# A change to a kernel

A Trainium2 kernel in raw Bass. Each change is traced through the code before it is run; then its result is given, and at the end why.

## The inputs

The reference program's inputs, by name, type and shape:

~~~text
x: float32 [100000, 128]
src: int32 [50000]
dst: int32 [50000]
edge_attr_32: float32 [50000, 32]
edge_type_8: int32 [50000]
L0_gnn_W: float32 [128, 128]
L0_gnn_b: float32 [128]
L1_gnn_weight: float32 [8, 128, 128]
L1_gnn_bias: float32 [128]
L2_gnn_W_enc1: float32 [128, 128]
L2_gnn_b_enc1: float32 [128]
L2_gnn_W_enc2: float32 [128, 64]
L2_gnn_b_enc2: float32 [64]
L2_gnn_W_dec1: float32 [64, 128]
L2_gnn_b_dec1: float32 [128]
L2_gnn_W_dec2: float32 [128, 128]
L2_gnn_b_dec2: float32 [128]
L3_gnn_W_fc: float32 [128, 128]
L3_gnn_W_attn: float32 [1, 288]
~~~

## The kernel

This version passes the check below. Parts that the changes do not touch are left out, as marked.

~~~python
import concourse.bass as bass
from concourse import mybir
from contextlib import ExitStack
F32 = mybir.dt.float32
F16 = mybir.dt.float16
I32 = mybir.dt.int32
ALU = mybir.AluOpType
ACT = mybir.ActivationFunctionType
AX = mybir.AxisListType
N, E, D, H2, DE, R = 100000, 50000, 128, 64, 32, 8
P = 128
EPS = 1e-5
BIG = 1e30
ROUND = 1.5 * 2 ** 23
K = 10
BR = P * K
NB = N // BR
PT = (N - NB * BR) // K
NC = (NB + 1) * K
SLOTS = 3
assert NB % SLOTS == 0 and PT * K + NB * BR == N
T = 392
LASTP = E // T
LASTN = E - LASTP * T
NPAIR = T // 2
RING = 7
UNROLL = 2 * RING
AHEAD = 4
# ... lines 29 to 35 stand in the diff
class Count:
    def __init__(self, sem, base):
        self.sem, self.base = sem, base
    def after(self, n):
        return self.base + n
def node_loop(eng, *stages):
    most = max(lag for _, lag in stages)
    peeled = (SLOTS + most + SLOTS - 1) // SLOTS
    def at(b):
        for fn, lag in stages:
            if 0 <= b - lag <= NB:
                fn((b - lag) // SLOTS, (b - lag) % SLOTS, PT if b - lag == NB else P)
    for b in range(peeled * SLOTS):
        at(b)
    with eng.Fori(peeled, NB // SLOTS) as r:
        for u in range(SLOTS):
            for fn, lag in stages:
                back = (lag - u + SLOTS - 1) // SLOTS if lag > u else 0
                fn(r - back if back else r, u - lag + back * SLOTS, P)
    for b in range(NB, NB + 1 + most):
        at(b)
class Pair:
    def __init__(self, r, u):
        while u >= UNROLL:
            r, u = r + 1, u - UNROLL
        while u < 0:
            r, u = r - 1, u + UNROLL
        self.r, self.u = r, u
        self.q = r * UNROLL + u
        self.n = r * (UNROLL // RING) + u // RING
        self.k, self.w = u % RING, u % 2
    def plus(self, d):
        return Pair(self.r, self.u + d)
def pair_loop(eng, *stages):
    def at(q):
        for fn, lag in stages:
            if 0 <= q - lag < NPAIR:
                fn(Pair(0, q - lag) if q - lag < UNROLL else Pair((q - lag) // UNROLL, (q - lag) % UNROLL))
    for q in range(UNROLL):
        at(q)
    with eng.Fori(1, NPAIR // UNROLL) as r:
        for u in range(UNROLL):
            for fn, lag in stages:
# ... lines 79 to 84 stand in the diff
        def sb(name, shape, dt=F32):
            return ctx.enter_context(nc.sbuf_tensor(name, shape, dt))
# ... lines 87 to 93 stand in the diff
                return Count(sem, base)
# ... lines 95 to 101 stand in the diff
        t_src = dram("t_src", (N, D))
        t_h1 = dram("t_h1", (N, D + 1))
        t_acc = dram("t_acc", (NR, D))
# ... lines 105 to 110 stand in the diff
        ident = sb("ident", [P, P])
        ones = sb("ones", [P, P])
# ... lines 113 to 116 left out
        zero = sb("zero", [P, 2 * D])
# ... lines 118 to 136 left out
        src_i = sb("src_i", [P, TX], I32)
# ... lines 138 to 140 left out
        dst_f = sb("dst_f", [P, TX])
        typ_f = sb("typ_f", [P, TX])
# ... lines 143 to 150 left out
        gidx = sb("gidx", [P, RING, 2], I32)
# ... lines 152 to 155 left out
        typr = sb("typr", [P, RING, 2])
# ... lines 157 to 167 left out
        ers = sb("ers", [P, 2, 4])
        esc = sb("esc", [P, 2, 4])
# ... lines 170 to 177 stand in the diff
        zero16 = sb("zero16", [P, P], F16)
        KD = K * D
        dense = sb("dense", [P, 15 * KD])
        def area(n):
            return dense[:, n * KD:(n + 1) * KD].rearrange("p (k f) -> p k f", k=K)
        xin = [area(i) for i in range(3)]
        ain = [area(3 + i) for i in range(3)]
        oa = [area(6 + i) for i in range(3)]
# ... lines 186 to 190 left out
        ob_h = tT
        dz = sb("dz", [P, SLOTS, K])
# ... lines 193 to 210 left out
        mv = sb("mv", [P, K, 2])
        var = sb("var", [P, K])
        std = sb("std", [P, K])
        rs = sb("rs", [P, K])
        sc = sb("sc", [P, SLOTS, K])
# ... lines 216 to 222 left out
        eas = [dense[:, i * EH * DE:(i + 1) * EH * DE].rearrange("p (t d) -> p t d", d=DE) for i in range(4)]
        prod = dense[:, 4 * EH * DE:5 * EH * DE].rearrange("p (t d) -> p t d", d=DE)
        se = sb("se", [P, T])
# ... lines 226 to 232 stand in the diff
        col = sb("col", [P, 12])
        keyend = sb("keyend", [P, T])
        cont = sb("cont", [P, T])
        closei = sb("closei", [P, 1], I32)
# ... lines 237 to 241 left out
        tick = ctx.enter_context(nc.semaphore("pool_tick"))
        phases = [0, 0, 0, 0, 0]
        block = ctx.enter_context(nc.Block())
        def end_phase(eng, who):
            phases[who] += 1
            eng.drain().then_inc(gate, 1)
            eng.wait_ge(gate, 5 * phases[who])
        SP, AC, VE, PE, PO = range(5)
        def rows_of(table, b, p):
# ... lines 251 to 273 stand in the diff
                   {"ld": slots(16), "lda": slots(32), "sto": slots(16)})
        A3 = phase("node", NPAIR, "ring bn mv var std rs nb h tr trc mm z dot e", {"gath": [0] * RING, "sto": [0] * RING})
        AE = phase("attributes", 1, "v", {"ld": [0] * 4})
        M3 = phase("softmax", 1, "v ready pe diff exp")
# ... lines 278 to 280 left out
        def edge_pool(gp, s, table, target, t_out, rows=None):
            def gath(p):
                gp.wait_ge(s["ring"].sem, s["ring"].after(p.q + 1))
                gp.sem_inc(tick, 1)
                for c in range(2):
                    gp.indirect_dma_start(rows[:, p.k, c, :], None, table,
                                          bass.IndirectOffsetOnAxis(ap=gidx[:, p.k, c:c + 1], axis=0)) \
                        .then_inc(s["gath"][p.k].sem, 16)
# ... lines 289 to 296 left out
                gp.wait_ge(s["tot"].sem, s["tot"].after(p.q + 1))
                gp.sem_inc(tick, 1)
                if needed(p.q):
                    gp.wait_ge(s["scat"].sem, s["scat"].after(p.q * 32))
# ... lines 301 to 303 left out
                                          t_out[:, p.k, c, :], None, compute_op=ALU.add).then_inc(s["scat"].sem, 16)
# ... lines 305 to 307 left out
                    gp.wait_ge(s["gath"][q % RING].sem, s["gath"][q % RING].after(32 * (q // RING + 1)))
            gp.wait_ge(s["scat"].sem, s["scat"].after(32 * NPAIR))
        def edge_vector(v, s, gi, key, more=None, early=None, between=None):
            def ring(p):
                if needed(p.q - RING + 1):
                    v.wait_ge(s["scat"].sem, s["scat"].after((p.q - RING + 1) * 32))
# ... lines 314 to 317 left out
                    .then_inc(s["ring"].sem, 1)
# ... lines 319 to 324 left out
                v.wait_ge(s["kt"].sem, s["kt"].after(p.q + 1))
                if needed(p.q - 1):
                    v.wait_ge(s["mm"].sem, s["mm"].after(p.q - 1))
# ... lines 328 to 349 left out
        def edge_tensor(pe, s, width, ready, rows, ring, prologue=None, ahead=None, between=None, after=None):
            def keys(p):
                pe.wait_ge(s["ring"].sem, s["ring"].after(p.q + 1))
# ... lines 353 to 357 left out
                i.then_inc(s["kt"].sem, 1)
# ... lines 359 to 370 left out
                    pe.wait_ge(s["tot"].sem, s["tot"].after(p.q - 1))
# ... lines 372 to 376 left out
                i.then_inc(s["mm"].sem, 1)
# ... lines 378 to 380 left out
        def run_pool(gp, s, ready, target, rows, z, total):
            def ends(p):
                gp.wait_ge(ready.sem, ready.after(p.q + 1))
                gp.sem_inc(tick, 1)
                for c in range(2):
                    gp.indirect_dma_start(target, bass.IndirectOffsetOnAxis(ap=sidx[:, p.k, c:c + 1], axis=0),
                                          rows[:, p.k, c, :], None, bounds_check=N - 1, oob_is_err=False) \
                        .then_inc(s["scat"][p.k].sem, 16)
            def close():
                for k in range(RING):
                    gp.wait_ge(s["scat"][k].sem, s["scat"][k].after(32 * NPAIR // RING))
                gp.wait_ge(z["total"].sem, z["total"].after(1))
                gp.sem_inc(tick, 1)
                gp.indirect_dma_start(target, bass.IndirectOffsetOnAxis(ap=closei[:, :], axis=0), total, None,
# ... lines 395 to 400 stand in the diff
                gp.sem_inc(tick, 1)
                for c in range(2):
# ... lines 403 to 412 stand in the diff
        def run_sums(v, s, p, totals, in0, in1):
            if needed(p.n):
                v.wait_ge(s["scat"][p.k].sem, s["scat"][p.k].after(p.n * 32))
            nc.vector.tensor_scalar(sidx[:, p.k, :], keyend[:, bass.ds(p.q * 2, 2)], 1.0, None, ALU.mult)
            if needed(p.q):
                v.wait_ge(s["second"].sem, s["second"].after(p.q))
            nc.vector.scalar_tensor_tensor(out=totals[:, p.k, 0, :], in0=totals[:, (p.k - 1) % RING, 1, :],
                                           scalar=cont[:, bass.ds(p.q * 2, 1)], in1=in0,
                                           op0=ALU.mult, op1=ALU.add).then_inc(s["first"].sem, 1)
            v.wait_ge(s["first"].sem, s["first"].after(p.q + 1))
            nc.vector.scalar_tensor_tensor(out=totals[:, p.k, 1, :], in0=totals[:, p.k, 0, :],
                                           scalar=cont[:, bass.ds(p.q * 2 + 1, 1)], in1=in1,
                                           op0=ALU.mult, op1=ALU.add).then_inc(s["second"].sem, 1)
        def run_close_vector(v, z, total, width):
            v.wait_ge(z["close"].sem, z["close"].after(1))
            nc.vector.tensor_copy(total, ps[:, SUMS:SUMS + width]).then_inc(z["total"].sem, 1)
        def run_close_tensor(pe, s, z, totals, width):
            pe.wait_ge(s["second"].sem, s["second"].after(NPAIR))
            nc.tensor.matmul(ps[:, SUMS:SUMS + width], share[:, :], totals[:, (NPAIR - 1) % RING, 1, :],
                             start=True, stop=True).then_inc(z["close"].sem, 1)
        def gathered(pe, s):
            def ready(p):
                pe.wait_ge(s["gath"][p.k].sem, s["gath"][p.k].after(p.n * 32 + 32))
# ... lines 436 to 438 left out
        def sums_out(a, s, p, t_out, width):
            if needed(p.q - RING + 1):
                a.wait_ge(s["scat"].sem, s["scat"].after((p.q - RING + 1) * 32))
            a.wait_ge(s["mm"].sem, s["mm"].after(p.q + 1))
            nc.scalar.activation(t_out[:, p.k, :, :], pair_of(SUMS + p.w * 512, width), ACT.Copy) \
                .then_inc(s["tot"].sem, 1)
        def edge_stats(v, s, p, tiles, meanwhile):
            if needed(p.q - 1):
                v.wait_ge(s["nb"].sem, s["nb"].after(p.q - 1))
            for j, t in enumerate(tiles):
                i = nc.vector.bn_stats(est[:, p.w, j, :], t)
            i.then_inc(s["bn"].sem, 1)
            v.wait_ge(s["bn"].sem, s["bn"].after(p.q + 1))
# ... lines 452 to 454 left out
            i.then_inc(s["mv"].sem, 1)
            v.wait_ge(s["mv"].sem, s["mv"].after(p.q + 1))
            nc.vector.tensor_scalar(evar[:, p.w, 0:len(tiles)], emv[:, p.w, 0:len(tiles), 1], EPS, None, ALU.add) \
                .then_inc(s["var"].sem, 1)
        def edge_scales(v, s, p, n):
            v.wait_ge(s["std"].sem, s["std"].after(p.q + 1))
            if needed(p.q - 1):
                v.wait_ge(s["h"].sem, s["h"].after(p.q - 1))
            nc.vector.reciprocal(ers[:, p.w, 0:n], estd[:, p.w, 0:n]).then_inc(s["rs"].sem, 1)
            v.wait_ge(s["rs"].sem, s["rs"].after(p.q + 1))
        def edge_bias(s, p, n, scale):
            nc.vector.scalar_tensor_tensor(out=enb[:, p.w, 0:n], in0=emv[:, p.w, 0:n, 0], scalar=-1.0,
                                           in1=scale[:, p.w, 0:n], op0=ALU.mult, op1=ALU.mult).then_inc(s["nb"].sem, 1)
        def edge_root(a, s, p, n):
            a.wait_ge(s["var"].sem, s["var"].after(p.q + 1))
            nc.scalar.activation(estd[:, p.w, 0:n], evar[:, p.w, 0:n], ACT.Sqrt).then_inc(s["std"].sem, 1)
        def edge_relu(a, s, p, pairs, scale):
            a.wait_ge(s["nb"].sem, s["nb"].after(p.q + 1))
# ... lines 473 to 478 left out
            i.then_inc(s["bn"].sem, 1)
            v.wait_ge(s["bn"].sem, s["bn"].after(b + 1))
# ... lines 481 to 484 left out
            i.then_inc(s["mv"].sem, 1)
            v.wait_ge(s["mv"].sem, s["mv"].after(b + 1))
            nc.vector.tensor_scalar(var[0:p, :], mv[0:p, :, 1], EPS, None, ALU.add).then_inc(s["var"].sem, 1)
        def rstd(v, s, b, p):
            v.wait_ge(s["std"].sem, s["std"].after(b + 1))
            nc.vector.reciprocal(rs[0:p, :], std[0:p, :]).then_inc(s["rs"].sem, 1)
            v.wait_ge(s["rs"].sem, s["rs"].after(b + 1))
# ... lines 492 to 496 left out
                                               op0=ALU.mult, op1=ALU.mult).then_inc(s["nb"].sem, 1)
            return body
        def root(a, s, b, p):
            a.wait_ge(s["var"].sem, s["var"].after(b + 1))
            nc.scalar.activation(std[0:p, :], var[0:p, :], ACT.Sqrt).then_inc(s["std"].sem, 1)
# ... lines 502 to 506 left out
        def ln_sync(sp, s, table):
            def load(r, u, p):
# ... lines 509 to 511 left out
                sp.dma_start(xin[u][0:p], rows_of(table, b, p)).then_inc(s["ld"][u].sem, 16)
            def store(r, u, p):
                b = r * SLOTS + u
                sp.wait_ge(s["h"].sem, s["h"].after(b + 1))
                sp.dma_start(rows_of(t_src, b, p), oa[u][0:p]).then_inc(s["sto"][u].sem, 16)
                sp.dma_start(rows_of(t_acc, b, p), oa[u][0:p]).then_inc(s["sto"][u].sem, 16)
# ... lines 518 to 521 left out
                sp.wait_ge(s["sto"][u].sem, s["sto"][u].after(per * len(range(u, NB + 1, SLOTS))))
# ... lines 523 to 525 left out
                v.wait_ge(s["ld"][u].sem, s["ld"][u].after(r * 16 + 16))
                stats(v, s, b, u, p, xin[u], d_src)
                rstd(v, s, b, p)
                nc.vector.tensor_tensor(sc[0:p, u, :], rs[0:p, :], dsl[0:p, u, :], ALU.mult).then_inc(s["sc"].sem, 1)
# ... lines 530 to 532 left out
                v.wait_ge(s["sc"].sem, s["sc"].after(b + 1))
                nc.vector.scalar_tensor_tensor(out=nbi[0:p, u, :], in0=mv[0:p, :, 0], scalar=-1.0, in1=sc[0:p, u, :],
                                               op0=ALU.mult, op1=ALU.mult).then_inc(s["nb"].sem, 1)
# ... lines 536 to 541 left out
                    a.wait_ge(s["sto"][u].sem, s["sto"][u].after(r * 32))
                a.wait_ge(s["nb"].sem, s["nb"].after(b + 1))
# ... lines 544 to 546 left out
        def _(sp):
            sp.dma_start(wn[:, :], w_l0).then_inc(S0["ld"].sem, 16)
            sp.dma_start(w1[:, :, :], w_l1.rearrange("r i o -> i r o")).then_inc(S0["ld"].sem, 16)
            sp.dma_start(we1s[:, :], we1).then_inc(S0["ld"].sem, 16)
            sp.dma_start(we2s[:, :], we2).then_inc(S0["ld"].sem, 16)
            for h in range(2):
                sp.dma_start(be2c[h * H2:(h + 1) * H2, :], be2.rearrange("(p a) -> p a", a=1)).then_inc(S0["ld"].sem, 16)
            sp.dma_start(wd2s[:, :], wd2).then_inc(S0["ld"].sem, 16)
            sp.dma_start(wfn[:, :], w_fc).then_inc(S0["ld"].sem, 16)
            sp.dma_start(acol[:, :], w_at[0, D + DE:2 * D + DE].rearrange("(p a) -> p a", a=1)).then_inc(S0["ld"].sem, 16)
# ... lines 557 to 559 left out
            for row_t, bias in ((b0b, b_l0), (b1b, b_l1), (bd2b, bd2)):
                sp.dma_start(row_t[:, :], bias.rearrange("(a n) -> a n", a=1).to_broadcast([P, D])).then_inc(S0["ld"].sem, 16)
            sp.dma_start(aeb[:, :], w_at[0:1, D:D + DE].to_broadcast([P, DE])).then_inc(S0["ld"].sem, 16)
            sp.wait_ge(S0["pad"].sem, S0["pad"].after(1))
            for h in range(2):
                sp.dma_start(wd1s[h * H2:(h + 1) * H2, h, :], wd1).then_inc(S0["ld"].sem, 16)
# ... lines 566 to 575 stand in the diff
            ln_sync(sp, A0, x)
            end_phase(sp, SP)
            for i in range(4):
                for lo, hi in ((0, 112), (112, LASTP)):
                    sp.dma_start(eas[i][lo:hi], ea[lo * T:hi * T, :].rearrange("(p t) d -> p t d", t=T)
                                 [:, i * EH:(i + 1) * EH, :]).then_inc(AE["ld"][i].sem, 16)
                n = min(max(LASTN - i * EH, 0), EH)
                if n:
# ... lines 584 to 594 stand in the diff
                sp.dma_start(ain[u][0:p], rows_of(t_acc, b, p)).then_inc(L0["lda"][u].sem, 16)
            def conv0_store(r, u, p):
                b = r * SLOTS + u
# ... lines 598 to 615 stand in the diff
                b = r * SLOTS + u
                if needed(b - SLOTS + 1):
                    sp.wait_ge(L2["add"].sem, L2["add"].after(b - SLOTS + 1))
                sp.dma_start(xin[u][0:p], rows_of(t_x, b, p)).then_inc(L2["ld"][u].sem, 16)
            def enc_sums(r, u, p):
# ... lines 621 to 627 stand in the diff
                sp.dma_start(rows_of(t_y, b, p), yout[u][0:p]).then_inc(L2["sto"][u].sem, 16)
            node_loop(sp, (enc_load, 0), (enc_sums, 1), (enc_store, 6))
# ... lines 630 to 673 left out
        def _(gp):
            gp.memset(ident[:, :], 0.0).then_inc(S0["made"].sem, 1)
            gp.memset(ones[:, :], 1.0).then_inc(S0["made"].sem, 1)
            gp.memset(earlier[:, :, :], 1.0).then_inc(S0["made"].sem, 1)
            gp.memset(zero[:, :], 0.0)
            gp.memset(zero16[:, :], 0.0)
# ... lines 680 to 685 stand in the diff
            gp.iota(spare[:, :], [[P, 2]], base=N, channel_multiplier=1, allow_small_or_imprecise_dtypes=True)
            gp.wait_ge(S0["made"].sem, S0["made"].after(3))
# ... lines 688 to 692 left out
            gp.wait_ge(S0["calc"].sem, S0["calc"].after(1))
            for f in (src_f, dst_f):
                i = gp.affine_select(out=f[:, 0:T], in_=f[:, 0:T], compare_op=ALU.is_ge, fill=float(N + LASTP), base=E - 1,
                                     pattern=[[-1, T]], channel_multiplier=-T)
            i.then_inc(S0["made"].sem, 1)
            end_phase(gp, PO)
# ... lines 699 to 718 stand in the diff
                b = r * SLOTS + u
                gp.wait_ge(L2["h"].sem, L2["h"].after(b + 1))
                gp.wait_ge(L2["lda"][u].sem, L2["lda"][u].after(r * 16 + 16))
# ... lines 722 to 733 stand in the diff
                b = r * SLOTS + u
                gp.wait_ge(L3["ld"][u].sem, L3["ld"][u].after(r * 16 + 16))
                gp.tensor_tensor(xin[u][0:p], xin[u][0:p], bd2b[0:p, :].rearrange("p (a f) -> p a f", a=1)
# ... lines 737 to 756 left out
        def softmax(v):
            n_v, turn = [0], [0]
# ... lines 759 to 843 left out
        def _(v):
# ... lines 845 to 867 left out
            def hot(pair):
# ... lines 869 to 913 left out
                    v.wait_ge(AE["v"].sem, AE["v"].after(4 * i + 4))
# ... lines 915 to 920 stand in the diff
                    nc.vector.tensor_tensor(cont[:, 1:T], dst_f[:, 1:T], dst_f[:, 0:T - 1], ALU.is_equal) \
                        .then_inc(C0["made"].sem, 1)
# ... lines 923 to 928 stand in the diff
            v.wait_ge(C0["turned"].sem, C0["turned"].after(1))
            nc.vector.tensor_scalar(share[:, :], ps[:, 0:P], dst_f[:, T - 1:T], None, ALU.is_equal) \
                .then_inc(C0["shared"].sem, 1)
            nc.vector.tensor_tensor(keyd[:, 0, 0:1], spare[:, 0:1], dst_f[:, T - 1:T], ALU.subtract)
            v.wait_ge(C0["shared"].sem, C0["shared"].after(1))
# ... lines 934 to 943 stand in the diff
                lo = j * NC // 2
                i = nc.vector.tensor_scalar(dis[1][:, lo:lo + NC // 2], ps[:, CNT + j * 512:CNT + j * 512 + NC // 2],
                                            1.0, None, ALU.add)
            i.then_inc(C0["v"].sem, 1)
            v.wait_ge(C0["root"].sem, C0["root"].after(1))
# ... lines 949 to 957 left out
            def conv0_rest(r, u, p):
# ... lines 959 to 964 left out
                v.wait_ge(L0["dz"].sem, L0["dz"].after(b + 1))
                v.wait_ge(L0["mm"].sem, L0["mm"].after(b + 1))
                for k in range(K):
                    i = nc.vector.scalar_tensor_tensor(out=oa[u][0:p, k, :], in0=ps[0:p, ZC + k * P:ZC + (k + 1) * P],
                                                       scalar=dz[0:p, u, k:k + 1], in1=b0b[0:p, :], op0=ALU.mult,
# ... lines 970 to 984 stand in the diff
                v.wait_ge(E1["txc"].sem, E1["txc"].after(p.q + 1))
                nc.vector.tensor_scalar(nsrc[:, bass.ds(p.q * 2, 2)], gn[:, p.k, :, D], 1.0, None, ALU.mult)
                for k in range(R):
# ... lines 988 to 995 stand in the diff
                    v.wait_ge(R2["second"].sem, R2["second"].after(p.q - RING + 1))
# ... lines 997 to 1003 stand in the diff
                edge_stats(v, E2, p, [g[:, p.k, c, :] for c in range(2)], e2_meanwhile)
            def e2_scales(p):
                edge_scales(v, E2, p, 2)
                nc.vector.tensor_tensor(esc[:, p.w, 0:2], ers[:, p.w, 0:2], enorm[:, p.w, :], ALU.mult) \
                    .then_inc(E2["sc"].sem, 1)
                v.wait_ge(E2["sc"].sem, E2["sc"].after(p.q + 1))
                edge_bias(E2, p, 2, esc)
            def e2_sums(p):
# ... lines 1012 to 1020 stand in the diff
                b = r * SLOTS + u
                if needed(b - SLOTS + 1):
                    v.wait_ge(L2["scal"].sem, L2["scal"].after(b - SLOTS + 1))
                v.wait_ge(L2["ld"][u].sem, L2["ld"][u].after(r * 16 + 16))
# ... lines 1025 to 1040 left out
            def enc_y(r, u, p):
# ... lines 1042 to 1048 left out
                nc.vector.tensor_tensor(yout[u][0:p], ps[0:p, 3072:3072 + K * H2].rearrange("p (k f) -> p k f", k=K),
                                        norm_of(u, p, H2, dz), ALU.mult).then_inc(L2["y"].sem, 1)
            node_loop(v, (enc_stats, 0), (enc_scale, 2), (enc_h_scales, 0), (enc_y, 5))
            end_phase(v, VE)
            def e3_ring(p):
                if needed(p.q - RING + 1):
                    v.wait_ge(R3["second"].sem, R3["second"].after(p.q - RING + 1))
# ... lines 1056 to 1068 stand in the diff
                b = r * SLOTS + u
                nc.vector.tensor_scalar(dz[0:p, u, :], dis[1][0:p, bass.ds(b * K, K)], 1.0, None, ALU.mult) \
                    .then_inc(L3["sc"].sem, 1)
                v.wait_ge(L3["lda"][u].sem, L3["lda"][u].after(r * 32 + 32))
                nc.vector.tensor_tensor(yin[u][0:p], yin[u][0:p], yown[u][0:p], ALU.add).then_inc(L3["own"].sem, 1)
                v.wait_ge(L3["sc"].sem, L3["sc"].after(b + 1))
# ... lines 1075 to 1142 left out
        def _(pe):
# ... lines 1144 to 1149 left out
            def counts(slot, o, first):
# ... lines 1151 to 1159 left out
            def count(p):
                for c in range(2):
                    t = p.q * 2 + c
                    pe.wait_ge(S0["hot"].sem, S0["hot"].after(t + 1))
                    counts(p.w * 2 + c, 0, isinstance(t, int) and t == 0).then_inc(S0["mm"].sem, 1)
# ... lines 1165 to 1197 left out
            def turn(p):
                pe.wait_ge(E1["gath"][p.k].sem, E1["gath"][p.k].after(p.n * 32 + 32))
                if needed(p.q - 1):
                    pe.wait_ge(E1["txc"].sem, E1["txc"].after(p.q - 1))
                for c in range(2):
                    o = TURN[p.w] + c * P
                    nc.tensor.transpose(ps[:, o:o + P], gn[:, p.k, c, 0:D], ident[:, :])
                for c in range(2):
                    o = TURN[p.w] + (2 + c) * P
                    i = nc.tensor.transpose(ps[:, o:o + P], typr[:, p.k, c:c + 1].to_broadcast([P, P]), ident[:, :])
                i.then_inc(E1["tx"].sem, 1)
            def products(p):
                pe.wait_ge(E1["masked"].sem, E1["masked"].after(p.q + 1))
                if needed(p.q - 1):
                    pe.wait_ge(E1["relu"].sem, E1["relu"].after(p.q - 1))
                for c in range(2):
                    o = XW + p.w * 512 + c * P
                    nc.tensor.matmul(ps[:, o:o + P], ones[0:1, :], b1b[0:1, :], start=True, stop=False)
                    for k in range(R):
# ... lines 1217 to 1233 stand in the diff
            def groups(p):
                return [(0, 4), (4, 8), (8, K)]
# ... lines 1236 to 1323 left out
        def _(a):
# ... lines 1325 to 1359 left out
            def turned_out(p):
                if needed(p.q - 1):
                    a.wait_ge(E1["masked"].sem, E1["masked"].after(p.q - 1))
# ... lines 1363 to 1378 stand in the diff
            def e2_body(p):
                edge_relu(a, E2, p, [(g[:, p.k, c, :], g[:, p.k, c, :]) for c in range(2)], esc)
            pair_loop(a, (e2_root, 0), (e2_body, 1))
# ... lines 1382 to 1464 left out
~~~

## The check

Each version is built for the chip and then run in the instruction-level simulator with its race detector on. The run must end, and the outputs must be finite and agree with the reference within bounds. A version can fail by a data race, a semaphore race, a deadlock, NaN or inf, wrong values, a read of memory that it has not written, or a refusal by the build. The simulator fills memory that was never written with NaN and refuses most reads of bytes that still belong to an earlier tile.

## Change 1, to the kernel above

~~~diff
--- before.py
+++ after.py
@@ -29,7 +29,13 @@
 SCORE_AHEAD = 3
 TX = T + 2 * AHEAD
 NR = N + 2 * P
-EXTRA = {"ring": AHEAD, "kt": 1, "tx": 2, "txc": 2, "masked": 1, "xw": 1}
+EXTRA = {"ring": AHEAD, "kt": 1}
+GROUP = 4
+GE = GROUP * P
+NGROUP = T * P // GE
+FULL = E // GE
+TAIL = (E - FULL * GE) // GROUP
+assert NGROUP == FULL + 1 and TAIL * GROUP == E - FULL * GE and NGROUP % RING == 0
 assert LASTP == P - 1 and NPAIR % UNROLL == 0 and NPAIR > UNROLL
 def needed(count):
     return not isinstance(count, int) or count > 0
@@ -79,6 +85,19 @@
                 fn(Pair(r, u).plus(-lag) if lag else Pair(r, u))
     for q in range(NPAIR, NPAIR + max(lag for _, lag in stages)):
         at(q)
+def group_loop(eng, *stages):
+    def at(g):
+        for fn, lag in stages:
+            if 0 <= g - lag < NGROUP:
+                fn((g - lag) // RING, (g - lag) % RING)
+    for g in range(RING):
+        at(g)
+    with eng.Fori(1, NGROUP // RING) as r:
+        for u in range(RING):
+            for fn, lag in stages:
+                fn(r - 1 if lag > u else r, (u - lag) % RING)
+    for g in range(NGROUP, NGROUP + max(lag for _, lag in stages)):
+        at(g)
 def gnn(nc, x, src, dst, ea, et, w_l0, b_l0, w_l1, b_l1, we1, be1, we2, be2, wd1, bd1, wd2, bd2,
         w_fc, w_at, out):
     with ExitStack() as ctx:
@@ -87,7 +106,7 @@
         def dram(name, shape):
             return nc.dram_tensor(name, shape, F32, kind="Internal").ap()
         made = {}
-        def phase(family, per, counts, slotted=None):
+        def phase(family, per, counts, slotted=None, extra={}):
             def count(name, total):
                 sem, base = made.get(f"{family}_{name}") or (ctx.enter_context(nc.semaphore(f"{family}_{name}")), 0)
                 made[f"{family}_{name}"] = sem, base + total
@@ -95,7 +114,7 @@
             names = {}
             for n in counts.split():
                 name, _, times = n.partition(":")
-                names[name] = count(name, per * int(times or 1) + EXTRA.get(name, 0) * (family == "edge"))
+                names[name] = count(name, per * int(times or 1) + extra.get(name, 0))
             for name, totals in (slotted or {}).items():
                 names[name] = [count(f"{name}{i}", n) for i, n in enumerate(totals)]
             return names
@@ -105,6 +124,8 @@
         t_x = dram("t_x", (NR, D))
         t_y = dram("t_y", (N, H2))
         t_yacc = dram("t_yacc", (NR, H2))
+        t_sum = dram("t_sum", (NR, D))
+        t_own = dram("t_own", (T * P, D))
         t_z = dram("t_z", (T, P, D))
         t_d = dram("t_d", (T, P, D))
         ps = ctx.enter_context(nc.psum_tensor("ps", [P, 4096], F32))
@@ -170,8 +191,11 @@
         enb = sb("enb", [P, 2, 4])
         tot = sb("tot", [P, RING, 2, D])
         msg = sb("msg", [P, 2, 2, D])
-        toty = sb("toty", [P, RING, 2, H2])
-        gy = sb("gy", [P, RING, 2, H2])
+        dsq = sb("dsq", [P, NGROUP * GROUP], I32)
+        lastd = sb("lastd", [1, NGROUP, 2], I32)
+        lastf = sb("lastf", [1, 2, NGROUP])
+        need = sb("need", [1, NGROUP], I32)
+        gq = sb("gq", [P, RING, GROUP], I32)
         xT = sb("xT", [P, 2, 2 * 2 * P])
         oneh_p = sb("oneh_p", [P, 4, P], F16)
         oneh_c = sb("oneh_c", [P, 4, NC], F16)
@@ -226,7 +250,14 @@
         xm = dense[:, 0:2 * R * 2 * P].rearrange("p (w r e) -> p w r e", w=2, r=R)
         gn = dense[:, 2 * R * 2 * P:2 * R * 2 * P + RING * 2 * (D + 1)].rearrange("p (k c f) -> p k c f", k=RING, c=2)
         gd = dense[:, 0:RING * 2 * D].rearrange("p (k c f) -> p k c f", k=RING, c=2)
-        zrow = area(8)
+        zrow = area(13)
+        toty = dense[:, 0:RING * 2 * H2].rearrange("p (k c f) -> p k c f", k=RING, c=2)
+        gy = dense[:, RING * 2 * H2:RING * 4 * H2].rearrange("p (k c f) -> p k c f", k=RING, c=2)
+        XG = 2 * R * 2 * P + RING * 2 * (D + 1)
+        heads1 = dense[:, XG:XG + RING * 2 * D].rearrange("p (k c f) -> p k c f", k=RING, c=2)
+        fresh1 = dense[:, XG + RING * 2 * D:XG + 2 * RING * 2 * D].rearrange("p (k c f) -> p k c f", k=RING, c=2)
+        gs = dense[:, 9 * KD:9 * KD + RING * GROUP * D].rearrange("p (u c f) -> p u c f", u=RING, c=GROUP)
+        assert RING * GROUP * D <= 3 * KD
         scans = [dense[:, 9 * KD + i * TX:9 * KD + (i + 1) * TX] for i in range(10)]
         e_, alpha = scans[0:2]
         fwd, bwd, same, nsame, gsame, gnot, wgt = (t[:, 0:T] for t in scans[3:])
@@ -251,23 +282,30 @@
             return table[bass.ds(b * BR, p * K), :].rearrange("(p k) f -> p k f", k=K)
         def slots(n):
             return [n * len(range(u, NB + 1, SLOTS)) for u in range(SLOTS)]
-        S0 = phase("setup", 1, "ld lde zero pad made calc deg hot mm root")
+        S0 = phase("setup", 1, "ld lde ldq zero pad made calc deg hot mm root")
         LN = "copy bn mv var std rs sc "
         A0 = phase("node", NB + 1, LN + "nb h", {"ld": slots(16), "sto": slots(32)})
         EN = "ring kt s cnt mdup sidx mm tot scat:32 "
         GA = {"gath": [32 * len(range(k, NPAIR + AHEAD, RING)) for k in range(RING)]}
-        E0 = phase("edge", NPAIR, EN + "hot count", GA)
+        E0 = phase("edge", NPAIR, EN + "hot count", GA, EXTRA)
+        EZ = phase("clear", 1, "zrow zeroed")
         C0 = phase("target_degrees", 1, "v close root made shared turned")
-        L0 = phase("node", NB + 1, LN + "nb dz h tr trc mm z xh res h1",
+        GP = {"gath": [32 * len(range(k, NPAIR, RING)) for k in range(RING)]}
+        SC = {"scat": [32 * len(range(k, NPAIR, RING)) for k in range(RING)]}
+        O0 = phase("edge", 1, "", {"gath": [16 * GROUP * (NGROUP // RING)] * RING})
+        K0 = phase("runs", NGROUP, "index", {"scat": [16 * (NGROUP // RING)] * RING})
+        L0 = phase("node", NB + 1, LN + "nb dz h tr trc mm z xh res h1 landed",
                    {"ld": slots(16), "lda": slots(16), "sto": slots(32)})
-        E1 = phase("edge", NPAIR, EN + "tx txc masked xw relu zrow zeroed", GA)
-        SC = {"scat": [32 * len(range(k, NPAIR, RING)) for k in range(RING)]}
-        E2 = phase("edge", NPAIR, "ring bn mv var std rs sc nb h", GA)
+        E1 = phase("edge", NPAIR, "ring tx txc masked xw relu", GP)
+        R1 = phase("runs", NPAIR, "first second", SC)
+        H1 = phase("rows", NPAIR, "run", {"load": [16 * len(range(k, NPAIR, RING)) for k in range(RING)]})
+        Z1 = phase("last_runs", 1, "made close total last:16")
+        E2 = phase("edge", NPAIR, "ring bn mv var std rs sc nb h", GP)
         R2 = phase("runs", NPAIR, "first second", SC)
         Z2 = phase("last_runs", 1, "made close total last:16")
         L2 = phase("node", NB + 1, LN + "nb h add dz scal tr trc mm relu mm2 y",
                    {"ld": slots(16), "lda": slots(16), "sto": slots(16)})
-        E3 = phase("edge", NPAIR, "ring", GA)
+        E3 = phase("edge", NPAIR, "ring", GP)
         R3 = phase("runs", NPAIR, "first second", SC)
         Z3 = phase("last_runs", 1, "made close total last:16")
         L3 = phase("node", NB + 1, "sc own scal tr trc d1 d1c d2 xb x3",
@@ -395,6 +433,31 @@
                                       compute_op=ALU.add).then_inc(z["last"].sem, 16)
                 gp.wait_ge(z["last"].sem, z["last"].after(16))
             return ends, close
+        def own_rows(gp, g, keep, progress, table):
+            def gath(r, u):
+                _, (blocks,) = nc.values_load_multi_w_load_instructions(
+                    need[0:1, bass.ds(r * RING + u, 1)], engines=[mybir.EngineType.Pool], min_val=1, max_val=NB + 1,
+                    skip_runtime_bounds_check_because="a target lies in one of the NB + 1 blocks")
+                gp.wait_ge(progress.sem, progress.after(blocks))
+                gp.sem_inc(tick, 1)
+                if needed(r):
+                    gp.wait_ge(keep["scat"][u].sem, keep["scat"][u].after(r * 16))
+                    gp.sem_inc(tick, 1)
+                gp.tensor_copy(gq[:, u, :], dsq[:, bass.ds((r * RING + u) * GROUP, GROUP)]).then_inc(keep["index"].sem, 1)
+                gp.wait_ge(keep["index"].sem, keep["index"].after(r * RING + u + 1))
+                gp.sem_inc(tick, 1)
+                for c in range(GROUP):
+                    gp.indirect_dma_start(gs[:, u, c, :], None, table,
+                                          bass.IndirectOffsetOnAxis(ap=gq[:, u, c:c + 1], axis=0)) \
+                        .then_inc(g["gath"][u].sem, 16)
+            def store(r, u):
+                gp.wait_ge(g["gath"][u].sem, g["gath"][u].after((r + 1) * 16 * GROUP))
+                gp.sem_inc(tick, 1)
+                gp.dma_start(t_own[bass.ds((r * RING + u) * GE, GE), :].rearrange("(p c) f -> p (c f)", c=GROUP),
+                             gs[:, u, :, :].rearrange("p c f -> p (c f)")).then_inc(keep["scat"][u].sem, 16)
+            group_loop(gp, (gath, 0), (store, 1))
+            for u in range(RING):
+                gp.wait_ge(keep["scat"][u].sem, keep["scat"][u].after(16 * NGROUP // RING))
         def rows_pool(gp, s, table, rows):
             def gath(p):
                 gp.wait_ge(s["ring"].sem, s["ring"].after(p.q + 1))
@@ -403,10 +466,7 @@
                     gp.indirect_dma_start(rows[:, p.k, c, :], None, table,
                                           bass.IndirectOffsetOnAxis(ap=gidx[:, p.k, c:c + 1], axis=0)) \
                         .then_inc(s["gath"][p.k].sem, 16)
-            def landed():
-                for q in range(NPAIR, NPAIR + AHEAD):
-                    gp.wait_ge(s["gath"][q % RING].sem, s["gath"][q % RING].after(32 * (q // RING + 1)))
-            return gath, landed
+            return gath
         def run_start(v, z, totals):
             nc.vector.memset(totals[:, RING - 1, 1, :], 0.0).then_inc(z["made"].sem, 1)
             v.wait_ge(z["made"].sem, z["made"].after(1))
@@ -566,10 +626,17 @@
             for idx, arr in ((src_i, src), (dst_i, dst), (typ_i, et)):
                 sp.dma_start(idx[0:LASTP, 0:T], arr[0:LASTP * T].rearrange("(p t) -> p t", t=T)).then_inc(S0["lde"].sem, 16)
                 sp.dma_start(idx[LASTP:P, 0:LASTN], arr[LASTP * T:E].rearrange("(p t) -> p t", p=1)).then_inc(S0["lde"].sem, 16)
-            for table in (t_acc, t_x, out):
+            sp.dma_start(dsq[:, 0:FULL * GROUP].rearrange("p (g c) -> p g c", c=GROUP), dst[0:FULL * GE].rearrange("(g p c) -> p g c", p=P, c=GROUP)) \
+                .then_inc(S0["ldq"].sem, 16)
+            sp.dma_start(dsq[0:TAIL, FULL * GROUP:NGROUP * GROUP], dst[FULL * GE:E].rearrange("(p c) -> p c", c=GROUP)) \
+                .then_inc(S0["ldq"].sem, 16)
+            sp.dma_start(lastd[:, 0:FULL, :], dst[0:FULL * GE].rearrange("(a g e) -> a g e", a=1, e=GE)
+                         [:, :, GE - 2:GE]).then_inc(S0["ldq"].sem, 16)
+            sp.dma_start(lastd[:, FULL, :], dst[E - 2:E].rearrange("(a e) -> a e", a=1)).then_inc(S0["ldq"].sem, 16)
+            for table in (t_acc, t_sum, t_x, out):
                 sp.dma_start(table[N:NR, :].rearrange("(p c) f -> p (c f)", c=2), zero[:, :]).then_inc(S0["zero"].sem, 16)
             sp.dma_start(t_yacc[N:NR, :].rearrange("(p c) f -> p (c f)", c=2), zero[:, 0:D]).then_inc(S0["zero"].sem, 16)
-            sp.wait_ge(S0["zero"].sem, S0["zero"].after(16 * 4))
+            sp.wait_ge(S0["zero"].sem, S0["zero"].after(16 * 5))
             sp.wait_ge(S0["ld"].sem, S0["ld"].after(16 * NLD))
             sp.wait_ge(S0["lde"].sem, S0["lde"].after(16 * 6))
             end_phase(sp, SP)
@@ -584,11 +651,21 @@
                     lo = LASTP * T + i * EH
                     sp.dma_start(eas[i][LASTP:P, 0:n, :], ea[lo:lo + n, :].rearrange("(p t) d -> p t d", p=1)) \
                         .then_inc(AE["ld"][i].sem, 16)
+            def clear(r, u, p):
+                b = r * SLOTS + u
+                if needed(b):
+                    sp.wait_ge(E0["scat"].sem, E0["scat"].after(b * 64))
+                sp.dma_start(rows_of(t_sum, b, p), zrow[0:p]).then_inc(EZ["zeroed"].sem, 16)
+                sp.dma_start(rows_of(t_yacc, b, p), zrow[0:p, :, 0:H2]).then_inc(EZ["zeroed"].sem, 16)
+            sp.wait_ge(EZ["zrow"].sem, EZ["zrow"].after(1))
+            node_loop(sp, (clear, 0))
+            sp.wait_ge(EZ["zeroed"].sem, EZ["zeroed"].after(32 * (NB + 1)))
+            sp.wait_ge(S0["ldq"].sem, S0["ldq"].after(16 * 4))
             end_phase(sp, SP)
             def conv0_load(r, u, p):
                 b = r * SLOTS + u
                 if needed(b - SLOTS + 1):
-                    sp.wait_ge(L0["xh"].sem, L0["xh"].after(b - SLOTS + 1))
+                    sp.wait_ge(L0["res"].sem, L0["res"].after(b - SLOTS + 1))
                 sp.dma_start(xin[u][0:p], rows_of(x, b, p)).then_inc(L0["ld"][u].sem, 16)
                 if needed(b - SLOTS + 1):
                     sp.wait_ge(L0["tr"].sem, L0["tr"].after(b - SLOTS + 1))
@@ -598,18 +675,20 @@
                 sp.wait_ge(L0["h1"].sem, L0["h1"].after(b + 1))
                 sp.dma_start(rows_of(t_x, b, p), oa[u][0:p]).then_inc(L0["sto"][u].sem, 16)
                 sp.dma_start(rows_of(t_h1, b, p), hb[u][0:p]).then_inc(L0["sto"][u].sem, 16)
+                if needed(b - 1):
+                    sp.wait_ge(L0["sto"][(u + 1) % SLOTS].sem, L0["sto"][(u + 1) % SLOTS]
+                               .after((r if u == SLOTS - 1 else r - 1) * 32 + 32))
+                    sp.sem_inc(L0["landed"].sem, 1)
             node_loop(sp, (conv0_load, 0), (conv0_store, 4))
             stored(sp, L0, 32)
+            sp.sem_inc(L0["landed"].sem, 2)
             end_phase(sp, SP)
-            def clear(r, u, p):
-                b = r * SLOTS + u
-                if needed(b):
-                    sp.wait_ge(E1["scat"].sem, E1["scat"].after(b * 64))
-                sp.dma_start(rows_of(t_acc, b, p), zrow[0:p]).then_inc(E1["zeroed"].sem, 16)
-                sp.dma_start(rows_of(t_yacc, b, p), zrow[0:p, :, 0:H2]).then_inc(E1["zeroed"].sem, 16)
-            sp.wait_ge(E1["zrow"].sem, E1["zrow"].after(1))
-            node_loop(sp, (clear, 0))
-            sp.wait_ge(E1["zeroed"].sem, E1["zeroed"].after(32 * (NB + 1)))
+            def load_own(p):
+                if needed(p.q - RING + 1):
+                    sp.wait_ge(H1["run"].sem, H1["run"].after(p.q - RING + 1))
+                sp.dma_start(heads1[:, p.k, :, :], t_own.rearrange("(p t) f -> p t f", t=T)[:, bass.ds(p.q * 2, 2), :]) \
+                    .then_inc(H1["load"][p.k].sem, 16)
+            pair_loop(sp, (load_own, 0))
             end_phase(sp, SP)
             end_phase(sp, SP)
             def enc_load(r, u, p):
@@ -621,7 +700,7 @@
                 b = r * SLOTS + u
                 if needed(b - SLOTS + 1):
                     sp.wait_ge(L2["tr"].sem, L2["tr"].after(b - SLOTS + 1))
-                sp.dma_start(ain[u][0:p], rows_of(t_acc, b, p)).then_inc(L2["lda"][u].sem, 16)
+                sp.dma_start(ain[u][0:p], rows_of(t_sum, b, p)).then_inc(L2["lda"][u].sem, 16)
             def enc_store(r, u, p):
                 b = r * SLOTS + u
                 sp.wait_ge(L2["y"].sem, L2["y"].after(b + 1))
@@ -680,6 +759,7 @@
             gp.memset(wd1s[:, :, :], 0.0)
             gp.memset(src_i[:, :], 0)
             gp.memset(dst_i[:, :], 0)
+            gp.memset(dsq[:, FULL * GROUP:NGROUP * GROUP], 0)
             gp.memset(typ_i[:, :], 0).then_inc(S0["pad"].sem, 1)
             gp.iota(ioc[:, :], [[1, NC]], base=0, channel_multiplier=0, allow_small_or_imprecise_dtypes=True)
             gp.iota(iop[:, :], [[1, P]], base=0, channel_multiplier=0, allow_small_or_imprecise_dtypes=True)
@@ -699,20 +779,16 @@
             end_phase(gp, PO)
             edge_pool(gp, E0, t_src, t_acc, tot, g)
             end_phase(gp, PO)
-            def conv0_xh(r, u, p):
-                b = r * SLOTS + u
-                gp.wait_ge(L0["h"].sem, L0["h"].after(b + 1))
-                gp.tensor_tensor(ob_h[u][0:p], xin[u][0:p], ob_h[u][0:p], ALU.add).then_inc(L0["xh"].sem, 1)
-            node_loop(gp, (conv0_xh, 0))
+            own_rows(gp, O0, K0, L0["landed"], t_x)
             end_phase(gp, PO)
-            edge_pool(gp, E1, t_h1, t_x, tot, gn)
+            gath1 = rows_pool(gp, E1, t_h1, gn)
+            ends1, close1 = run_pool(gp, R1, H1["run"], t_x, fresh1, Z1, msg[:, 0, 0, :])
+            pair_loop(gp, (gath1, 0), (ends1, 6))
+            close1()
             end_phase(gp, PO)
-            gath2, landed2 = rows_pool(gp, E2, t_x, g)
-            ends2, close2 = run_pool(gp, R2, R2["second"], t_acc, tot, Z2, msg[:, 0, 0, :])
-            for q in range(AHEAD):
-                gath2(Pair(0, q))
-            pair_loop(gp, (lambda p: gath2(p.plus(AHEAD)), 0), (ends2, 2))
-            landed2()
+            gath2 = rows_pool(gp, E2, t_x, g)
+            ends2, close2 = run_pool(gp, R2, R2["second"], t_sum, tot, Z2, msg[:, 0, 0, :])
+            pair_loop(gp, (gath2, 0), (ends2, 4))
             close2()
             end_phase(gp, PO)
             def enc_add(r, u, p):
@@ -722,12 +798,9 @@
                 gp.tensor_tensor(ain[u][0:p], ain[u][0:p], xin[u][0:p], ALU.add).then_inc(L2["add"].sem, 1)
             node_loop(gp, (enc_add, 0))
             end_phase(gp, PO)
-            gath3, landed3 = rows_pool(gp, E3, t_y, gy)
+            gath3 = rows_pool(gp, E3, t_y, gy)
             ends3, close3 = run_pool(gp, R3, R3["second"], t_yacc, toty, Z3, msg[:, 0, 0, 0:H2])
-            for q in range(AHEAD):
-                gath3(Pair(0, q))
-            pair_loop(gp, (lambda p: gath3(p.plus(AHEAD)), 0), (ends3, 2))
-            landed3()
+            pair_loop(gp, (gath3, 0), (ends3, 3))
             close3()
             end_phase(gp, PO)
             def dec_xb(r, u, p):
@@ -915,6 +988,7 @@
             def e0_between(pair):
                 target_hot(pair)
                 if isinstance(pair.q, int) and pair.q == 0:
+                    nc.vector.memset(zrow, 0.0).then_inc(EZ["zrow"].sem, 1)
                     nc.vector.memset(se[:, :], 0.0)
                     nc.vector.memset(cont[:, 0:1], 0.0)
                     nc.vector.memset(keyend[:, T - 1:T], float(2 * NR))
@@ -923,6 +997,16 @@
                     v.wait_ge(C0["made"].sem, C0["made"].after(1))
                     nc.vector.scalar_tensor_tensor(out=keyend[:, 0:T - 1], in0=cont[:, 1:T], scalar=float(2 * NR),
                                                    in1=dst_f[:, 0:T - 1], op0=ALU.mult, op1=ALU.add)
+                if isinstance(pair.q, int) and pair.q == 1:
+                    v.wait_ge(S0["ldq"].sem, S0["ldq"].after(16 * 4))
+                    nc.vector.tensor_copy(lastf[:, 0, :], lastd[:, :, 1]).then_inc(C0["made"].sem, 1)
+                    v.wait_ge(C0["made"].sem, C0["made"].after(2))
+                    nc.vector.tensor_scalar(lastf[:, 1, :], lastf[:, 0, :], 1.0 / BR, 0.5 / BR - 0.5, ALU.mult, ALU.add) \
+                        .then_inc(C0["made"].sem, 1)
+                    v.wait_ge(C0["made"].sem, C0["made"].after(3))
+                    nc.vector.tensor_scalar(lastf[:, 0, :], lastf[:, 1, :], ROUND, None, ALU.add).then_inc(C0["made"].sem, 1)
+                    v.wait_ge(C0["made"].sem, C0["made"].after(4))
+                    nc.vector.tensor_scalar(need[:, :], lastf[:, 0, :], 1.0 - ROUND, None, ALU.add)
                 if isinstance(pair.q, int) and 3 <= pair.q < 7:
                     attributes(pair.q - 3)
             edge_vector(v, E0, dst_i, src_f, between=e0_between)
@@ -934,10 +1018,10 @@
             nc.vector.tensor_tensor_reduce(out=junk[:, 0, 0:P], in0=share[:, :], in1=earlier[:, 0, 0:P], scale=1.0,
                                            scalar=0.0, op0=ALU.mult, op1=ALU.add, accum_out=cnt[:, 0, 0:1]) \
                 .then_inc(C0["made"].sem, 1)
-            v.wait_ge(C0["made"].sem, C0["made"].after(2))
+            v.wait_ge(C0["made"].sem, C0["made"].after(5))
             nc.vector.scalar_tensor_tensor(out=mdup[:, 0, 0:1], in0=cnt[:, 0, 0:1], scalar=1.0, in1=keyd[:, 0, 0:1],
                                            op0=ALU.min, op1=ALU.mult).then_inc(C0["made"].sem, 1)
-            v.wait_ge(C0["made"].sem, C0["made"].after(3))
+            v.wait_ge(C0["made"].sem, C0["made"].after(6))
             nc.vector.tensor_tensor(closei[:, :], mdup[:, 0, 0:1], dst_f[:, T - 1:T], ALU.add)
             v.wait_ge(C0["close"].sem, C0["close"].after(1))
             for j in range(2):
@@ -970,15 +1054,19 @@
                                                        op1=ALU.add)
                 i.then_inc(L0["z"].sem, 1)
                 v.wait_ge(L0["z"].sem, L0["z"].after(b + 1))
+                nc.vector.scalar_tensor_tensor(out=oa[u][0:p], in0=oa[u][0:p], scalar=0.0, in1=xin[u][0:p],
+                                               op0=ALU.max, op1=ALU.add).then_inc(L0["xh"].sem, 1)
                 v.wait_ge(L0["xh"].sem, L0["xh"].after(b + 1))
-                nc.vector.scalar_tensor_tensor(out=oa[u][0:p], in0=oa[u][0:p], scalar=0.0, in1=ob_h[u][0:p],
-                                               op0=ALU.max, op1=ALU.add).then_inc(L0["res"].sem, 1)
+                v.wait_ge(L0["h"].sem, L0["h"].after(b + 1))
+                nc.vector.tensor_tensor(oa[u][0:p], oa[u][0:p], ob_h[u][0:p], ALU.add).then_inc(L0["res"].sem, 1)
                 v.wait_ge(L0["res"].sem, L0["res"].after(b + 1))
                 stats(v, L0, b, u, p, oa[u], dis[0])
             node_loop(v, (conv0_slot, 0), (row_scales(v, L0), 2), (conv0_rest, 1))
             end_phase(v, VE)
-            def type_ring(p):
-                nc.vector.tensor_scalar(typr[:, p.k, :], typ_f[:, bass.ds(p.q * 2, 2)], 1.0, None, ALU.mult)
+            def e1_ring(p):
+                nc.vector.tensor_scalar(gidx[:, p.k, :], src_i[:, bass.ds(p.q * 2, 2)], 1.0, None, ALU.mult)
+                nc.vector.tensor_scalar(typr[:, p.k, :], typ_f[:, bass.ds(p.q * 2, 2)], 1.0, None, ALU.mult) \
+                    .then_inc(E1["ring"].sem, 1)
             def mask(p):
                 if needed(p.q - 1):
                     v.wait_ge(E1["xw"].sem, E1["xw"].after(p.q - 1))
@@ -988,8 +1076,16 @@
                     i = nc.vector.scalar_tensor_tensor(out=xm[:, p.w, k, :], in0=xT[:, p.w, 2 * P:4 * P], scalar=float(k),
                                                        in1=xT[:, p.w, 0:2 * P], op0=ALU.is_equal, op1=ALU.mult)
                 i.then_inc(E1["masked"].sem, 1)
-            nc.vector.memset(zrow, 0.0).then_inc(E1["zrow"].sem, 1)
-            edge_vector(v, E1, src_i, dst_f, type_ring, mask)
+            def e1_sums(p):
+                v.wait_ge(E1["relu"].sem, E1["relu"].after(p.q + 1))
+                run_sums(v, R1, p, tot, msg[:, p.w, 0, :], msg[:, p.w, 1, :])
+                v.wait_ge(H1["load"][p.k].sem, H1["load"][p.k].after(p.n * 16 + 16))
+                v.wait_ge(R1["second"].sem, R1["second"].after(p.q + 1))
+                nc.vector.tensor_tensor(fresh1[:, p.k, :, :], tot[:, p.k, :, :], heads1[:, p.k, :, :], ALU.add) \
+                    .then_inc(H1["run"].sem, 1)
+            run_start(v, Z1, tot)
+            pair_loop(v, (e1_ring, 0), (mask, 3), (e1_sums, 5))
+            run_close_vector(v, Z1, msg[:, 0, 0, :], D)
             end_phase(v, VE)
             def e2_ring(p):
                 if needed(p.q - RING + 1):
@@ -997,7 +1093,6 @@
                 nc.vector.tensor_scalar(gidx[:, p.k, :], src_i[:, bass.ds(p.q * 2, 2)], 1.0, None, ALU.mult) \
                     .then_inc(E2["ring"].sem, 1)
             def e2_meanwhile(p):
-                e2_ring(p.plus(AHEAD))
                 nc.vector.tensor_scalar(enorm[:, p.w, :], nsrc[:, bass.ds(p.q * 2, 2)], 1.0, None, ALU.mult)
             def e2_stats(p):
                 v.wait_ge(E2["gath"][p.k].sem, E2["gath"][p.k].after(p.n * 32 + 32))
@@ -1012,9 +1107,7 @@
                 v.wait_ge(E2["h"].sem, E2["h"].after(p.q + 1))
                 run_sums(v, R2, p, tot, g[:, p.k, 0, :], g[:, p.k, 1, :])
             run_start(v, Z2, tot)
-            for q in range(AHEAD):
-                e2_ring(Pair(0, q))
-            pair_loop(v, (e2_stats, 0), (e2_scales, 1), (e2_sums, 2))
+            pair_loop(v, (e2_ring, 0), (e2_stats, 3), (e2_scales, 4), (e2_sums, 5))
             run_close_vector(v, Z2, msg[:, 0, 0, :], D)
             end_phase(v, VE)
             def enc_stats(r, u, p):
@@ -1056,13 +1149,10 @@
                 nc.vector.tensor_scalar(gidx[:, p.k, :], src_i[:, bass.ds(p.q * 2, 2)], 1.0, None, ALU.mult) \
                     .then_inc(E3["ring"].sem, 1)
             def e3_sums(p):
-                e3_ring(p.plus(AHEAD))
                 v.wait_ge(E3["gath"][p.k].sem, E3["gath"][p.k].after(p.n * 32 + 32))
                 run_sums(v, R3, p, toty, gy[:, p.k, 0, :], gy[:, p.k, 1, :])
             run_start(v, Z3, toty)
-            for q in range(AHEAD):
-                e3_ring(Pair(0, q))
-            pair_loop(v, (e3_sums, 0))
+            pair_loop(v, (e3_ring, 0), (e3_sums, 3))
             run_close_vector(v, Z3, msg[:, 0, 0, 0:H2], H2)
             end_phase(v, VE)
             def dec_scale(r, u, p):
@@ -1217,17 +1307,8 @@
                         i = nc.tensor.matmul(ps[:, o:o + P], xm[:, p.w, k, c * P:(c + 1) * P], w1[:, k, :],
                                              start=False, stop=(k == R - 1))
                 i.then_inc(E1["xw"].sem, 1)
-            def e1_start():
-                turn(Pair(0, 0))
-                turn(Pair(0, 1))
-                products(Pair(0, 0))
-            def turn_ahead(p):
-                turn(p.plus(2))
-            def products_ahead(p):
-                products(p.plus(1))
-            def relu_ready(p):
-                pe.wait_ge(E1["relu"].sem, E1["relu"].after(p.q + 1))
-            edge_tensor(pe, E1, D, relu_ready, msg, 2, e1_start, turn_ahead, products_ahead)
+            pair_loop(pe, (turn, 0), (products, 1))
+            run_close_tensor(pe, R1, Z1, tot, D)
             end_phase(pe, PE)
             run_close_tensor(pe, R2, Z2, tot, D)
             end_phase(pe, PE)
@@ -1363,16 +1444,12 @@
                 a.wait_ge(E1["tx"].sem, E1["tx"].after(p.q + 1))
                 nc.scalar.activation(xT[:, p.w, :], ps[:, TURN[p.w]:TURN[p.w] + 4 * P], ACT.Copy) \
                     .then_inc(E1["txc"].sem, 1)
-            turned_out(Pair(0, 0))
-            turned_out(Pair(0, 1))
-            def e1_body(p):
-                turned_out(p.plus(2))
+            def e1_relu(p):
                 if needed(p.q - 1):
-                    a.wait_ge(E1["mm"].sem, E1["mm"].after(p.q - 1))
+                    a.wait_ge(R1["second"].sem, R1["second"].after(p.q - 1))
                 a.wait_ge(E1["xw"].sem, E1["xw"].after(p.q + 1))
                 nc.scalar.activation(msg[:, p.w, :, :], pair_of(XW + p.w * 512), ACT.Relu).then_inc(E1["relu"].sem, 1)
-                sums_out(a, E1, p, tot, D)
-            pair_loop(a, (e1_body, 0))
+            pair_loop(a, (turned_out, 0), (e1_relu, 2))
             end_phase(a, AC)
             def e2_root(p):
                 edge_root(a, E2, p, 2)
~~~

### Trace

**Step 1. The diff in order.**
- `EXTRA` keeps ring and kt. `GROUP`, `GE`, `NGROUP`, `FULL`, `TAIL` and `group_loop` are new, and `phase` takes `extra`.
- DRAM gains t_sum and t_own. SBUF gains dsq, lastd, lastf, need and gq; toty and gy move into dense. zrow becomes `area(13)`; heads1, fresh1 and gs are views of dense.
- Counters: ldq, EZ, O0, K0, landed, R1, H1 and Z1 are added. E1 is reduced, and E2 and E3 lose their extra rings and gathers.
- Pool gains `own_rows` and loses `landed()`.
- SP loads dsq and lastd, clears t_sum and t_yacc during E0, counts landed in conv0, and loads t_own rows in E1.
- Vector computes `need`, takes over the residual add, and runs E1 by run sums. E2 and E3 use lagged stages.
- PE and ACT E1 loops become (turn 0, products 1) and (turned_out 0, e1_relu 2).

**Step 2. Constants and space.** GE = 512, NGROUP = 98, FULL = 97 (49664 edges), TAIL = 336/4 = 84, and 98 % 7 = 0, so the asserts hold. SBUF loses 7168 bytes (toty, gy) and gains 1568+784+784+392+112 = 3640, so it shrinks.

**Step 3. Dense overlaps.** KD = 1280.
- E1: xm ends at 4096, gn at 5902 = XG, heads1 at 7694, fresh1 at 9486. They are disjoint.
- E0: prod begins after four eas parts. If EH is T/4 = 98, it ends at 15680, and zrow starts at 16640.
- L0: gs covers 11520 to 15104, areas 9 to 11. Do conv0's hb or tT lie there? Lines 186 to 190 are left out, so this stays unseen. The printed xin, ain and oa end at 11520.
- E3: toty and gy take 0 to 1792. No printed line of that phase uses those bytes.

**Step 4. dsq and need.** The pad memset of dsq precedes the typ_i memset that increments `pad`; SP waits on pad before the tail DMA. Partitions 84 to 127 of group 97 keep index 0. Vector and SP both wait for the whole 64 on ldq, never a part.

need: for x = 1280b the value is b − 0.4996, for x = 1280b + 1279 it is b + 0.4996. Both round to b, since the 0.0004 margin far exceeds an fp32 ulp at 78. The result is b + 1, in 1..79. `C0["made"]` runs 1 (cont), 2, 3, 4, then waits at 5 and 6: renumbered correctly. lastf[0] is rewritten only after the wait for 3.

**Step 5. Clear.** `after(b * 64)` reaches 4992 of 6272. Pool waits for q·32 before scatter q, so the counter is exact. The memset is at pair 0, so SP does not hang. The zero wait, 16·5, matches four tables plus t_yacc.

**Step 6. landed.** For b = 2, u = 2, r = 0: slot 0 at 32, which is block 0. For b = 3, u = 0, r = 1: slot 1 at 32, block 1. For b = 78: block 76, total 77. After `stored`, +2 gives 79. Slot (u+1)%3 receives its next store only at b+1, so no later DMA can fill the count. The value `blocks` therefore means that many blocks are in HBM. `sem_inc` follows a completed wait, so sequencer execution is sufficient.

**Step 7. own_rows.** gath(0,0) waits for blocks, copies gq, waits index 1, and issues four gathers of 16. store waits 64(r+1). In the loop u = 0 calls store(r−1, 6), and after it store(13, 6) closes group 97. gs and gq reuse waits `scat` at r·16; the final wait is 224, K0's total. O0's gath total is 64·14 = 896, agreeing. Rows g·512 + 4p + c are edge numbers, and `(p t)` with t = 392 reads edge 392p + t: 50176 rows are written, including padding. SWDGE stores are completed by semaphore before the gate.

A sorted dst makes the last element bound the group; the run scatter relies on the same order.

**Step 8. conv0 residual.** Vector now computes max(z,0)+xin, waits xh, waits h, then adds ob_h. The sum is the same. xin is reloaded after res, which follows both h and Vector's read. Which line orders the xin load before Vector's new read? Vector waits z and mm(b) before it, and h only after it. The old Pool read had h. Lines 949 to 957, 959 to 964 and ACT's conv0 are left out; an ld wait, or ACT's h preceding trc(b) on its queue, would order it. No printed line shows a failure, yet this is a real risk. The ob_h reuse wait is likewise unseen; the old Vector read already ended at res.

**Step 9. E1 reuse and progress.** v at iteration q: ring(q), mask(q−3), sums(q−5).
- gidx and typr: before ring(q), mask(q−4) waited txc(q−4), behind turn(q−7), which waited its gather. gn is read by turn and by mask(q−7), both earlier.
- xm waits xw(q−2), xT waits masked(q−2), PSUM TURN waits txc(q−2), XW waits relu(q−2), msg waits second(q−2).
- Cycle check at q = 10: v needs txc(7) and relu(5). products(7) in PE iteration 8 needs masked(7), from v iteration 10. relu(7) in ACT iteration 9 needs second(5), also v iteration 10. v iteration 10 needs only txc(7), xw(5), relu(5) and heads(5), all earlier. Progress holds.
- Pool iteration 10 does ends(4), needing run(4) from v iteration 9, which needs no gather after 6.
- fresh1 and tot slots are rewritten after `scat` at n·32, behind Pool's wait for run. heads1 waits run(q−7).
- Last trip: q = 195 gives scat 224 + 896 per slot, as `close` expects.

**Step 10. E1 values.** A run end writes own row plus its sum. A run crossing partitions has no write at column T−1, as keyend there is 2·NR, and close adds the carried part. Own is counted once either way, even when the run ends at T−1, where t_x still holds the own row. t_x has spare rows for duplicates, zeroed in setup. E2 now accumulates in t_sum, and enc_sums reads t_sum.

**Step 11. E2 and E3.** E2 ring(q) waits second(q−7), which protects g and gidx. ends2(q−4) needs v iteration q+1, which needs gath(q−2). ends3(q−3) needs v iteration q, which needs gath(q−3). No cycle. Rings number 196 and gathers 896 per slot, matching GP, and every gather is waited on by v, so the removed `landed` loses nothing.

**Step 12. Phase alignment and operands.** Each engine keeps its number of `end_phase` calls in the changed sections. Pool touches no PSUM. Integer to float copies of lastd are small integers and exact.

**Step 13. Weighing.** The printed lines show no fault. The riskiest new access traced to an end is Pool's gather of t_x while conv0 still stores; `gp.wait_ge(progress.sem, progress.after(blocks))` closes it. Left open by unseen lines are Vector's read of xin before its h wait and gs in areas 9 to 11; either would show as a data race. The forecast is a pass.

Verdict before the run: it passes the check (chance of passing: 70 in 100).

### Result

The version was refused by the build.

~~~text
loaded_wait: it waits on a semaphore against a value that is loaded from memory and that nothing bounds; a chip waits for ever on a negative one: load it with value_load(min_val=, max_val=), which asserts them, or wait against max(value, 0): ['Pool_tmp_load_need_2249', 'Pool_tmp_load_need_2269', 'Pool_tmp_load_need_2292', 'Pool_tmp_load_need_2315', 'Pool_tmp_load_need_2338', 'Pool_tmp_load_need_2361', 'Pool_tmp_load_need_2384', 'Pool_tmp_
~~~

## Trying a fix

The message, cut off in its list of names, says that Pool's waits compare a semaphore with values loaded from `need`, here named `Pool_tmp_load_need_2249` and onwards, which nothing bounds. The line is `gp.wait_ge(progress.sem, progress.after(blocks))` in `own_rows`. `blocks` comes from the load above it. That load declares `min_val=1, max_val=NB + 1`, but the added `skip_runtime_bounds_check_because=` drops the assertion of those limits. The arithmetic of `need` gives 1 to 79, yet the build sees only a word from memory, and a negative one would wait for ever. A repair has to assert the limits where the value is loaded. Dropping the skip argument does so for each copy of `gath`, and it keeps the exact block count. No other printed wait takes a loaded value.

~~~diff
--- before.py
+++ after.py
@@ -437,6 +437,5 @@
             def gath(r, u):
                 _, (blocks,) = nc.values_load_multi_w_load_instructions(
-                    need[0:1, bass.ds(r * RING + u, 1)], engines=[mybir.EngineType.Pool], min_val=1, max_val=NB + 1,
-                    skip_runtime_bounds_check_because="a target lies in one of the NB + 1 blocks")
+                    need[0:1, bass.ds(r * RING + u, 1)], engines=[mybir.EngineType.Pool], min_val=1, max_val=NB + 1)
                 gp.wait_ge(progress.sem, progress.after(blocks))
                 gp.sem_inc(tick, 1)
~~~

Without the skip, the load should assert 1 to 79 before the wait, so the build has a bound to rely on. The computed values lie inside it, so the assertion should never fire. The call may still not count as the asserting form that the message names. The refusal came before the simulator, so a race on `xin` in conv0 or an overlap of `gs` with left-out areas may have been hidden. A pass is more likely than not. Chance of passing: 66 in 100.

The patched version passed the check.

The run confirms that the same load without the skip argument is accepted and that nothing in the rest of change 1 fails the check; the patched version was not run on a chip. The patch cures the fault: the limits 1 and `NB + 1` are now asserted. The skip argument is the only thing that differs between the refused load and the accepted one. The patch gives up no part of the change and only adds the assertions on Pool. Asserting the limits at the load was not the only repair, as the try had it: the message also accepts a wait against `max(value, 0)`.

## Why change 1 failed

The rule comes from the message: a wait must not compare a semaphore against a value from memory that nothing bounds. Limits in the call are no bound while their run-time check is skipped with a reason in prose. Before the change, the printed waits took constants or loop expressions as thresholds, so this question could not arise.

On a chip. The build refuses this version, so no program exists and nothing reaches a chip.

The trace in hindsight. Step 7 passed over the place: "gath(0,0) waits for blocks, copies gq, waits index 1". It took `blocks` as a good threshold and never examined how it was loaded. Step 4 had shown that the data give 1..79, but that concerns valid inputs and is no bound that the program enforces. Step 12, on operands, did not visit the new load either. Step 13 then named this very wait as the line that closes the riskiest access. Its sentence "The printed lines show no fault" is false, and so is its forecast of a pass.

The printed code showed the weakness: `skip_runtime_bounds_check_because="a target lies in one of the NB + 1 blocks"` stands directly above the wait. The recounts in steps 2, 4, 6 and 9 hold. The races left open in steps 3 and 8 could not show in the refused version; the patched version, with those lines unchanged, passed the check.

To carry over. When a change makes a semaphore threshold depend on a value loaded from memory, check that the load asserts its bounds at run time, or that the wait is against `max(value, 0)`; `min_val` and `max_val` beside a skipped bounds check did not satisfy this build.
